# A change to a kernel

A Trainium2 kernel in Tile. Each change is traced through the code before it is run; then its result is given, and at the end why.

## The inputs

From the reference program:

~~~python
kernel_name = 'mk_flamingo_gated_d4_seqx_r4_ef3dc3'
~~~

The reference program's inputs, by name, type and shape:

~~~text
x: float32 [8, 256, 256]
ctx_1024: float32 [8, 256, 256]
mask_1x1xSxS2_bk1: bool [1, 1, 256, 256]
mask_BxS2_bf0: bool [8, 256]
g_xattn: float32 [4]
g_ffn: float32 [4]
L0_xattn_Wq: float32 [256, 256]
L0_xattn_Wk: float32 [256, 256]
L0_xattn_Wv: float32 [256, 256]
L0_xattn_Wo: float32 [256, 256]
L0_ffn_Wr: float32 [256, 8]
L0_ffn_br: float32 [8]
L0_ffn_W_up: float32 [4, 256, 682]
L0_ffn_b_up: float32 [4, 682]
L0_ffn_W_down: float32 [8, 682, 256]
L0_ffn_b_down: float32 [8, 256]
L1_xattn_Wq_w: float32 [256, 256]
L1_xattn_Wq_b: float32 [256]
L1_xattn_Wk_w: float32 [256, 256]
L1_xattn_Wk_b: float32 [256]
L1_xattn_Wv_w: float32 [256, 256]
L1_xattn_Wv_b: float32 [256]
L1_xattn_Wo_w: float32 [256, 256]
L1_xattn_Wo_b: float32 [256]
L1_ffn_rhs: float32 [256, 256]
L2_xattn_wq: float32 [256, 256]
L2_xattn_bq: float32 [256]
L2_xattn_wk: float32 [256, 256]
L2_xattn_bk: float32 [256]
L2_xattn_wv: float32 [256, 256]
L2_xattn_bv: float32 [256]
L2_xattn_wo: float32 [256, 256]
L2_xattn_bo: float32 [256]
L2_ffn_w1_w: float32 [1024, 256]
L2_ffn_w1_s: float32 [1024]
L2_ffn_w2_w: float32 [1024, 256]
L2_ffn_w2_s: float32 [1024]
L2_ffn_h1_w: float32 [1024, 1024]
L2_ffn_h1_s: float32 [1024]
L2_ffn_h2_w: float32 [1024, 1024]
L2_ffn_h2_s: float32 [1024]
L2_ffn_w3_w: float32 [256, 1024]
L2_ffn_w3_s: float32 [256]
L3_xattn_Wq: float32 [256, 256]
L3_xattn_bq: float32 [256]
L3_xattn_Wkv: float32 [256, 512]
L3_xattn_bkv: float32 [512]
L3_xattn_Wo: float32 [256, 256]
L3_xattn_bo: float32 [256]
L3_ffn_router_w: float32 [8, 256]
L3_ffn_w1: float32 [8, 256, 1024]
L3_ffn_w2: float32 [8, 1024, 256]
~~~

## The kernel

This version passes the check below. Parts that the changes do not touch are left out, as marked.

~~~python
from contextlib import ExitStack
import numpy as np
import concourse.bass as bass
import concourse.tile as tile
from concourse import mybir
from concourse.masks import make_identity
from concourse._compat import with_exitstack
F32 = mybir.dt.float32
BF16 = mybir.dt.bfloat16
I32 = mybir.dt.int32
U8 = mybir.dt.uint8
AF = mybir.ActivationFunctionType
ALU = mybir.AluOpType
AX = mybir.AxisListType
PSUM = bass.MemoryType.PSUM
P = 128
B, S, D = 8, 256, 256
N = B * S
NT = N // P
H, DK = 16, 16
HP = 32
NG = 4
E = 8
F0 = 682
F0C = [(c * P, min(P, F0 - c * P)) for c in range((F0 + P - 1) // P)]
TOPK0 = N // E
HID = 1024
CAP3 = int(1.25 * N / E * 2)
R_KEYMASK = DK
R_MAX = DK + 1
BIG = -1.0e30
RND = 12582912.0
@with_exitstack
def flamingo_kernel(ctx: ExitStack, tc: tile.TileContext, a: dict, out: bass.AP):
    nc = tc.nc
    const = ctx.enter_context(tc.tile_pool(name="const", bufs=1))
    xp = ctx.enter_context(tc.tile_pool(name="x", bufs=1))
    wp = ctx.enter_context(tc.tile_pool(name="w_attn", bufs=1))
    fw = ctx.enter_context(tc.tile_pool(name="w_ffn", bufs=2))
    lp = ctx.enter_context(tc.tile_pool(name="ln", bufs=2))
    ps_s = ctx.enter_context(tc.tile_pool(name="ps_s", bufs=2, space=PSUM))
    ps_m = ctx.enter_context(tc.tile_pool(name="ps_m", bufs=2, space=PSUM))
    ps_o = ctx.enter_context(tc.tile_pool(name="ps_o", bufs=2, space=PSUM))
    def psum_s(name):
        return ps_s.tile([P, 2, 2, 256], F32, tag="s", name=name)
    def psum_m(name):
        return ps_m.tile([P, 512], F32, tag="m", name=name)
    def psum_o(name):
        return ps_o.tile([P, 512], F32, tag="o", name=name)
    x_t = []
    for i in range(NT):
        t = xp.tile([P, D], F32, tag=f"x{i}", name=f"x{i}")
        nc.sync.dma_start(out=t, in_=a["x"][i * P : (i + 1) * P, :])
        x_t.append(t)
    ident = const.tile([P, P], F32, tag="ident", name="ident")
    make_identity(nc, ident)
    ident_b = const.tile([P, P], BF16, tag="ident_b", name="ident_b")
    nc.vector.tensor_copy(ident_b, ident)
    ones_b = const.tile([P, P], BF16, tag="ones_b", name="ones_b")
    nc.vector.memset(ones_b, 1.0)
    ones_f = const.tile([P, P], F32, tag="ones_f", name="ones_f")
    nc.vector.memset(ones_f, 1.0)
    tri_b = const.tile([P, P], BF16, tag="tri_b", name="tri_b")
    nc.gpsimd.affine_select(
        out=tri_b, in_=ones_b, compare_op=ALU.is_gt, fill=0.0, base=0,
        pattern=[[1, P]], channel_multiplier=-1,
    )
    desc = const.tile([P, E], F32, tag="desc", name="desc")
    nc.gpsimd.iota(desc, pattern=[[-1, E]], base=E, channel_multiplier=0, allow_small_or_imprecise_dtypes=True)
    tg = const.tile([P, 8], F32, tag="tg", name="tg")
    nc.scalar.dma_start(out=tg, in_=a["gates"].partition_broadcast(P))
    nc.scalar.activation(tg, tg, AF.Tanh)
    lnT = [xp.tile([P, 2, 512], F32, tag=f"lnT{i}", name=f"lnT{i}") for i in range(4)]
    def load_attn(l):
        w = {}
        for n, rows, cols in (("wq", 2, NG * P), ("wk", 2, NG * P), ("wv", 2, D), ("wo", NG, D)):
            w[n] = wp.tile([P, rows, cols], F32, tag=n, name=f"{n}{l}")
            nc.sync.dma_start(out=w[n], in_=a[f"{n}{l}"].rearrange("(c p) n -> p c n", p=P))
        for n in ("qb", "kb"):
            w[n] = wp.tile([P, NG], F32, tag=n, name=f"{n}{l}")
            nc.sync.dma_start(out=w[n], in_=a[f"{n}{l}"])
        if l > 0:
            for n in ("vb", "ob"):
                w[n] = wp.tile([1, D], F32, tag=n, name=f"{n}{l}")
                nc.sync.dma_start(out=w[n], in_=a[f"{n}{l}"])
        return w
    w_att = load_attn(0)
    ctxT = []
    for b in range(B):
        t = xp.tile([P, 2, S], F32, tag=f"ctxT{b}", name=f"ctxT{b}")
        nc.scalar.dma_start(
            out=t, in_=a["ctxT"][:, b * S : (b + 1) * S].rearrange("(c p) n -> p c n", p=P)
        )
        ctxT.append(t)
    mb0, mb0T = [const.tile([P, 2, 256], BF16, tag=n, name=n) for n in ("mb0", "mb0T")]
    nan0 = const.tile([P, S], F32, tag="nan0", name="nan0")
    for dst, n in ((mb0, "mask0"), (mb0T, "mask0T")):
        u = lp.tile([P, 2, 256], U8, tag="mask_u8", name=f"{n}_u8")
        nc.scalar.dma_start(out=u, in_=a[n].rearrange("(t p) k -> p t k", p=P))
        if n == "mask0T":
            m01 = lp.tile([P, 2, 256], BF16, tag="mask_b", name="mask_b", bufs=1)
            nc.vector.tensor_copy(m01, u)
            ps = psum_m("masked0")[:, 0:S]
            for kt in range(2):
                nc.tensor.matmul(ps, ones_b, m01[:, kt, :], start=(kt == 0), stop=(kt == 1))
            nc.vector.tensor_scalar(nan0, ps, float(S), None, ALU.is_lt)
        nc.vector.tensor_scalar(dst, u, BIG, None, ALU.mult)
    nc.vector.reciprocal(nan0, nan0)
    nc.vector.tensor_scalar(nan0, nan0, 0.0, None, ALU.mult)
    u2 = const.tile([P, B, S], U8, tag="mask2_u8", name="mask2_u8")
    nc.scalar.dma_start(out=u2, in_=a["mask2"].partition_broadcast(P))
    nan2 = const.tile([P, B], F32, tag="nan2", name="nan2")
    nc.vector.tensor_reduce(nan2, u2, axis=AX.X, op=ALU.min)
    nc.vector.tensor_scalar(nan2, nan2, -1.0, 1.0, ALU.mult, ALU.add)
    nc.vector.reciprocal(nan2, nan2)
    nc.vector.tensor_scalar(nan2, nan2, 0.0, None, ALU.mult)
    emask = const.tile([1, P], BF16, tag="emask", name="emask")
    nc.vector.memset(emask, 0.0)
    nc.vector.memset(emask.rearrange("p (j r) -> p j r", r=HP)[:, :, R_KEYMASK], 1.0)
    sel = const.tile([P, 4, HP], F32, tag="sel", name="sel")
    nc.vector.tensor_copy(
        sel,
        ident.rearrange("p (j r) -> p j r", r=HP)[:, :, DK : DK + 1].to_broadcast([P, 4, HP]),
    )
    nms = [const.tile([P, 2, NG, P], F32, tag=f"nm{k}", name=f"nm{k}") for k in range(2)]
    for nm in nms:
        nc.gpsimd.memset(nm, 0.0)
    def layernorm(n, each=None):
        mv = lp.tile([P, NT, 2], F32, tag="ln_mv", name=f"mv{n}")
        for i in range(NT):
            st = lp.tile([P, 6], F32, tag="ln_st", name=f"st{n}_{i}", bufs=4)
            nc.vector.bn_stats(st, x_t[i])
            nc.vector.bn_aggr(mv[:, i, :], st)
        rs = lp.tile([P, NT], F32, tag="ln_rs", name=f"rs{n}")
        nc.vector.tensor_scalar(rs, mv[:, :, 1], 1e-5, None, ALU.add)
        nc.scalar.activation(rs, rs, AF.Sqrt)
        nc.vector.reciprocal(rs, rs)
        for b in range(B):
            if each is None:
                ps = psum_m(f"lnps{n}_{b}").rearrange("p (c t n) -> p c t n", c=2, t=2)
            for t in range(2):
                i = 2 * b + t
                xn = lp.tile([P, D], F32, tag="xn", name=f"xn{n}_{i}", bufs=3)
                nc.vector.tensor_scalar(
                    xn, x_t[i], mv[:, i, 0:1], rs[:, i : i + 1], ALU.subtract, ALU.mult
                )
                if each is not None:
                    each(i, xn)
                    continue
                for c in range(2):
                    nc.tensor.transpose(ps[:, c, t, :], xn[:, c * P : (c + 1) * P], ident)
            if each is None:
                nc.scalar.copy(
                    lnT[b // 2][:, :, (b % 2) * S : (b % 2 + 1) * S],
                    ps.rearrange("p c t n -> p c (t n)"),
                )
    @with_exitstack
    def attention(ctx, l, mode, w):
        ap2 = ctx.enter_context(tc.tile_pool(name=f"attn{l}", bufs=2))
        sm = ctx.enter_context(tc.tile_pool(name=f"attn_small{l}", bufs=2))
        if mode == "head":
            sp = ctx.enter_context(tc.tile_pool(name=f"scores{l}", bufs=6))
        else:
            ep = ctx.enter_context(tc.tile_pool(name=f"exps{l}", bufs=2))
        Vs = [ap2.tile([P, 2, H, HP], F32, tag=f"V{k}", bufs=1, name=f"V{l}_{k}") for k in range(2)]
        for V in Vs:
            nc.gpsimd.memset(V[:, :, :, DK:], 0.0)
            if mode == "key":
                nc.gpsimd.memset(V[:, :, :, DK : DK + 1], 1.0)
        def project(b):
            xb = lnT[b // 2][:, :, (b % 2) * S : (b % 2 + 1) * S]
            qT = ap2.tile([P, NG, S], F32, tag="qT", name=f"qT{l}_{b}")
            kT = ap2.tile([P, NG, S], F32, tag="kT", name=f"kT{l}_{b}")
            V = Vs[b % 2]
            masked = l == 2
            if masked:
                mrow = sm.tile([1, S], BF16, tag="mrow", name=f"mrow{b}")
                nc.vector.tensor_scalar(mrow, u2[0:1, b, :], BIG, None, ALU.mult)
            for g in range(NG):
                ps = psum_m(f"qk{l}_{b}_{g}")
                for c in range(2):
                    nc.tensor.matmul(
# ... lines 183 to 185 left out
                for c in range(2):
                    nc.tensor.matmul(
                        ps[:, S:], w["wk"][:, c, g * P : (g + 1) * P], ctxT[b][:, c, :],
                        start=(c == 0), stop=(c == 1 and not masked),
                    )
                if masked:
                    nc.tensor.matmul(
                        ps[:, S:], emask, mrow, start=False, stop=True
                    )
                nc.scalar.activation(qT[:, g, :], ps[:, 0:S], AF.Identity, bias=w["qb"][:, g : g + 1])
                nc.vector.tensor_scalar(kT[:, g, :], ps[:, S:], w["kb"][:, g : g + 1], None, ALU.add)
            ps = psum_m(f"v{l}_{b}").rearrange("p (t n) -> p t n", t=2)
            for t in range(2):
# ... lines 199 to 207 left out
        def units():
            return [(g, jp) for g in range(NG) for jp in range(2)]
# ... lines 210 to 234 left out
        def put_maxima(b, qT):
            nm = nms[b % 2]
            for gp in range(2):
                ps = psum_m(f"nmT{l}_{b}_{gp}")
                for k in range(4):
                    nc.tensor.transpose(
                        ps[:, k * P : (k + 1) * P], nm[:, k % 2, 2 * gp + k // 2, :], ident
                    )
                q2 = qT[:, 2 * gp : 2 * gp + 2, :].rearrange("p g n -> p (g n)")
                nc.vector.tensor_tensor(q2, q2, ps, ALU.add)
        def scores(b, g, jp, qT, kT, rows):
            ps = psum_s(f"sc{l}_{b}_{g}_{jp}")
            masked = mode == "key" and l == 0
# ... lines 248 to 262 left out
            return ps
        def weighted(po, g, heads, v_of, e_of, cols=slice(0, S)):
            for kt in range(2):
                for j in heads:
                    nc.tensor.matmul(
                        po[j * HP : (j + 1) * HP, g % 2, cols], v_of(j, kt), e_of(j, kt),
                        start=(kt == 0), stop=(kt == 1),
                    )
        def psum_av(b, gp):
            return psum_o(f"av{l}_{b}_{gp}").rearrange("p (g n) -> p g n", g=2)
        def finish(b, oT):
            po = psum_m(f"po{l}_{b}").rearrange("p (t n) -> p t n", t=2)
            for t in range(2):
                for g in range(NG):
                    nc.tensor.matmul(
                        po[:, t, :], oT[:, g, t * P : (t + 1) * P], w["wo"][:, g, :],
                        start=(g == 0), stop=(g == NG - 1 and l == 0),
                    )
                if l > 0:
                    nc.tensor.matmul(po[:, t, :], ones_f[0:1, :], w["ob"], start=False, stop=True)
                xi = x_t[2 * b + t]
                nc.vector.scalar_tensor_tensor(xi, po[:, t, :], tg[:, l : l + 1], xi, ALU.mult, ALU.add)
        def out_tile(b):
            return ap2.tile([P, NG, S], F32, tag="oT", name=f"oT{l}_{b}")
        def key_first(b):
            qT, kT, V = project(b)
            maxima(b, qT, kT)
            return qT, kT, V
        def key_second(b, qT, kT, V):
# ... lines 292 to 294 left out
            def second(g, jp, e):
# ... lines 296 to 302 left out
                if g % 2 == 1 and jp == 1:
# ... lines 304 to 307 left out
                    r = sm.tile([P, 2 * S], F32, tag="rden", name=f"rden{l}_{b}_{g}")
# ... lines 309 to 318 left out
            for g, jp in units():
                ps = scores(b, g, jp, qT, kT, R_MAX + 1)
                e = ep.tile([P, 2, 2, 256], F32, tag="e", name=f"e{l}_{b}_{g}_{jp}")
# ... lines 322 to 327 left out
        def head_first(b):
            qT, kT, V = project(b)
            sc = {
                (qh, kt): sp.tile([P, H, P], F32, tag="sc", name=f"sc{l}_{b}_{qh}_{kt}")
# ... lines 332 to 340 left out
            for (qh, kt), s in sc.items():
                m = sm.tile([P, P], F32, tag="hm", name=f"hm{l}_{b}_{qh}_{kt}")
# ... lines 343 to 345 left out
                z = sm.tile([P, P], F32, tag="hz", name=f"hz{l}_{b}_{qh}_{kt}")
# ... lines 347 to 364 left out
        def query_first(b):
            return project(b)
        def query_second(b, qT, kT, V):
            oT = out_tile(b)
            po = {}
            def second(g, jp, e, v):
                if g % 2 == 0 and jp == 0:
                    po[0] = psum_av(b, g // 2)
                weighted(
                    po[0], g, (2 * jp, 2 * jp + 1),
                    lambda j, kt: v[:, j % 2, kt, :],
                    lambda j, kt: e[:, j % 2, kt, :],
                )
                if g % 2 == 1 and jp == 1:
                    nc.scalar.copy(oT[:, g - 1 : g + 1, :], po[0])
            last = None
            for g, jp in units():
                ps = scores(b, g, jp, qT, kT, DK)
                h = 4 * g + 2 * jp
                e = ep.tile([P, 2, 2, 256], F32, tag="e", name=f"e{l}_{b}_{g}_{jp}")
                m = sm.tile([P, 2, 2], F32, tag="qm", name=f"qm{l}_{b}_{g}_{jp}")
                z = sm.tile([P, 2, 2], F32, tag="qz", name=f"qz{l}_{b}_{g}_{jp}")
                v = sm.tile([P, 2, 2, HP], F32, tag="qv", name=f"qv{l}_{b}_{g}_{jp}")
# ... lines 388 to 405 left out
        first, second_ = {
            "key": (key_first, key_second),
            "head": (head_first, head_second),
            "query": (query_first, query_second),
        }[mode]
# ... lines 411 to 415 left out
    sm = rt = big = None
    def open_ffn(stack, l):
        nonlocal sm, rt, big
        sm = stack.enter_context(tc.tile_pool(name=f"ffn_small{l}", bufs=2))
        rt = stack.enter_context(tc.tile_pool(name=f"route{l}", bufs=1))
        big = stack.enter_context(tc.tile_pool(name=f"hidden{l}", bufs=2))
    def router(l, w_name, b_name):
        wr = sm.tile([P, 2, E], F32, tag="wr", name=f"wr{l}")
        nc.sync.dma_start(out=wr, in_=a[w_name].rearrange("(c p) e -> p c e", p=P))
        ps = psum_m(f"lg{l}")[:, 0 : NT * E].rearrange("p (t e) -> p t e", e=E)
        for i in range(NT):
            for c in range(2):
                nc.tensor.matmul(
                    ps[:, i, :], lnT[i // 4][:, c, (i % 4) * P : (i % 4 + 1) * P], wr[:, c, :],
                    start=(c == 0), stop=(c == 1),
                )
        pr = rt.tile([P, NT, E], F32, tag="pr", name=f"pr{l}")
        if b_name is not None:
            br = sm.tile([P, E], F32, tag="br", name=f"br{l}")
            nc.sync.dma_start(out=br, in_=a[b_name].partition_broadcast(P))
            nc.vector.tensor_tensor(pr, ps, br.unsqueeze(1).to_broadcast([P, NT, E]), ALU.add)
        else:
            nc.vector.tensor_copy(pr, ps)
        m = rt.tile([P, NT], F32, tag="rm", name=f"rm{l}")
        nc.vector.tensor_reduce(m, pr, axis=AX.X, op=ALU.max)
        nc.vector.tensor_tensor(pr, pr, bc_e(m), ALU.subtract)
        nc.scalar.activation(pr, pr, AF.Exp)
        nc.vector.tensor_reduce(m, pr, axis=AX.X, op=ALU.add)
        nc.vector.reciprocal(m, m)
        nc.vector.tensor_tensor(pr, pr, bc_e(m), ALU.mult)
        return pr
    def bc_e(m):
        return m.unsqueeze(2).to_broadcast([P, NT, E])
    def bc_t(m):
        return m.unsqueeze(1).to_broadcast([P, NT, E])
    def counts_before(name, oh):
        cum = rt.tile([P, NT, E], BF16, tag="cum", name=f"cum{name}")
        nc.vector.memset(cum[:, 0, :], 0.0)
        for i in range(1, NT):
            nc.vector.tensor_tensor(cum[:, i, :], cum[:, i - 1, :], oh[:, i - 1, :], ALU.add)
        ps = psum_m(f"before{name}")[:, 0 : NT * E]
        nc.tensor.matmul(ps, tri_b, oh.rearrange("p t e -> p (t e)"), start=True, stop=False)
        nc.tensor.matmul(ps, ones_b, cum.rearrange("p t e -> p (t e)"), start=False, stop=True)
        return ps.rearrange("p (t e) -> p t e", e=E)
    def count_all(name, oh):
        c = rt.tile([P, E], BF16, tag="cnt", name=f"cnt{name}", bufs=2)
        with nc.allow_low_precision(reason="counts up to 16 are exact"):
            nc.vector.tensor_reduce(c, oh.rearrange("p t e -> p e t"), axis=AX.X, op=ALU.add)
        ps = psum_m(f"count{name}")[:, 0:E]
        nc.tensor.matmul(ps, ones_b, c, start=True, stop=True)
        return ps
    @with_exitstack
    def ffn0(ctx, l):
        open_ffn(ctx, 0)
        pr = router(0, "Wr0", "br0")
        th = rt.tile([P, E], I32, tag="th", name="th")
        nc.vector.memset(th, 0)
        for bit in range(29, -1, -1):
            cand = rt.tile([P, E], I32, tag="cand", name=f"cand{bit}", bufs=2)
            nc.vector.tensor_scalar(cand, th, 1 << bit, None, ALU.bitwise_or)
            ge = rt.tile([P, NT, E], BF16, tag="ge", name=f"ge{bit}", bufs=2)
            nc.vector.tensor_tensor(ge, pr, bc_t(cand.bitcast(F32)), ALU.is_ge)
            ps = count_all(f"_{bit}", ge)
            take = rt.tile([P, E], I32, tag="take", name=f"take{bit}", bufs=2)
            nc.vector.tensor_scalar(take, ps, float(TOPK0), float(1 << bit), ALU.is_ge, ALU.mult)
            nc.vector.tensor_tensor(th, th, take, ALU.bitwise_or)
        thf = th.bitcast(F32)
        sel = rt.tile([P, NT, E], BF16, tag="ge", name="sel", bufs=2)
        eq = rt.tile([P, NT, E], BF16, tag="eq", name="eq")
        nc.vector.tensor_tensor(sel, pr, bc_t(thf), ALU.is_gt)
        nc.vector.tensor_tensor(eq, pr, bc_t(thf), ALU.is_equal)
        ps = count_all("_gt", sel)
        need = rt.tile([P, E], F32, tag="need", name="need")
        nc.vector.tensor_scalar(need, ps, -1.0, float(TOPK0), ALU.mult, ALU.add)
        rank = counts_before("_eq", eq)
        gate = rt.tile([P, NT, E], F32, tag="gate", name="gate0")
        nc.vector.tensor_tensor(gate, rank, bc_t(need), ALU.is_lt)
        nc.vector.tensor_tensor(gate, gate, eq, ALU.mult)
        nc.vector.tensor_tensor(gate, gate, sel, ALU.add)
        nc.vector.tensor_tensor(gate, gate, pr, ALU.mult)
        nc.vector.tensor_scalar(gate, gate, tg[:, 4:5], None, ALU.mult)
        bd = sm.tile([E, D], F32, tag="bd", name="bd")
        nc.sync.dma_start(out=bd, in_=a["bd0"])
        for q in range(4):
            ps = psum_m(f"gT{q}")
            gT = sm.tile([E, 512], F32, tag="gT", name=f"gT{q}", bufs=1)
            for k in range(4):
                nc.tensor.transpose(ps[0:E, k * P : (k + 1) * P], gate[:, 4 * q + k, :], ident)
            nc.scalar.copy(gT, ps[0:E, :])
            for k in range(4):
                po = psum_o(f"gb{q}_{k}")[:, 0:D]
                nc.tensor.matmul(po, gT[:, k * P : (k + 1) * P], bd, start=True, stop=True)
                xi = x_t[4 * q + k]
                nc.vector.tensor_tensor(xi, xi, po, ALU.add)
        bu = sm.tile([P, 4, len(F0C)], F32, tag="bu", name="bu")
        nc.sync.dma_start(out=bu, in_=a["bu0"])
        def up(g, hf, wu):
            mid = big.tile([P, len(F0C), 1024], F32, tag="big", name=f"mid{g}_{hf}")
            for fc, (f0, fn) in enumerate(F0C):
                ps = psum_s(f"up{g}_{hf}_{fc}").rearrange("p a b n -> p a (b n)")
                for tb in range(2):
                    for c in range(2):
                        nc.tensor.matmul(
                            ps[:fn, tb, :], wu[:, c, f0 : f0 + fn], lnT[2 * hf + tb][:, c, :],
                            start=(c == 0), stop=(c == 1),
                        )
                nc.scalar.activation(
                    mid[:fn, fc, :], ps[:fn].rearrange("p a n -> p (a n)"), AF.Silu,
                    bias=bu[:fn, g, fc : fc + 1],
                )
            return mid
        def down(g, hf, mid, wd):
            for k in range(8):
                i = 8 * hf + k
                po = psum_o(f"dn{g}_{i}").rearrange("p (e n) -> p e n", e=2)
                for e in range(2):
                    for fc, (f0, fn) in enumerate(F0C):
                        nc.tensor.matmul(
                            po[:, e, :], mid[:fn, fc, k * P : (k + 1) * P], wd[e][:fn, fc, :],
                            start=(fc == 0), stop=(fc == len(F0C) - 1),
                        )
                for e in range(2):
                    nc.vector.scalar_tensor_tensor(
                        x_t[i], po[:, e, :], gate[:, i, 2 * g + e : 2 * g + e + 1], x_t[i],
                        ALU.mult, ALU.add,
                    )
        last = None
        for g in range(4):
            wu = fw.tile([P, 2, F0], F32, tag="wa", name=f"wu{g}")
            nc.sync.dma_start(out=wu, in_=a["wu0"][g].rearrange("(c p) f -> p c f", p=P))
            wd = []
            for e in range(2):
                t = fw.tile([P, len(F0C), D], F32, tag="wb", bufs=3, name=f"wd{g}_{e}")
# ... lines 549 to 559 left out
    def quantise(name, dst, src, scale_out):
        nc.vector.tensor_reduce(scale_out, src, axis=AX.X, op=ALU.max, apply_absolute_value=True)
        nc.vector.tensor_scalar(scale_out, scale_out, 1e-12, 1.0 / 127.0, ALU.max, ALU.mult)
        r = sm.tile([P, 1], F32, tag="qr", name=f"qr{name}", bufs=4)
        nc.vector.reciprocal(r, scale_out)
        t = sm.tile([P, D], F32, tag="qt", name=f"qt{name}")
        nc.vector.tensor_scalar(t, src, r, RND, ALU.mult, ALU.add)
        nc.vector.tensor_scalar(t, t, RND, 127.0, ALU.subtract, ALU.min)
        nc.vector.tensor_scalar(dst, t, -127.0, None, ALU.max)
    @with_exitstack
    def ffn1(ctx, n):
        open_ffn(ctx, 1)
        rT = sm.tile([P, 2, D], F32, tag="rT", name="rT", bufs=1)
        nc.sync.dma_start(out=rT, in_=a["rhs1T"].rearrange("(c p) n -> p c n", p=P))
        rq = sm.tile([P, 2, D], BF16, tag="rq", name="rq", bufs=1)
        rsc = sm.tile([P, 2], F32, tag="rsc", name="rsc", bufs=1)
        for c in range(2):
            quantise(f"r{c}", rq[:, c, :], rT[:, c, :], rsc[:, c : c + 1])
        rqT = sm.tile([P, 2, D], BF16, tag="rqT", name="rqT", bufs=1)
        for c in range(2):
            ps = ps_m.tile([P, 2, P], BF16, tag="m", name=f"rqT{c}")
# ... lines 581 to 583 left out
        sb = sm.tile([P, D], F32, tag="sb", name="sb1", bufs=1)
        ps = psum_m("sb1")[:, 0:D]
        for c in range(2):
            dg = sm.tile([P, P], F32, tag="dg", name=f"dg{c}")
# ... lines 588 to 590 left out
        def each(i, xn):
            xq = sm.tile([P, D], BF16, tag="xq", name=f"xq{i}")
            sc = sm.tile([P, 1], F32, tag="xsc", name=f"xsc{i}", bufs=4)
            quantise(f"x{i}", xq, xn, sc)
            ps = ps_m.tile([P, 2, P], BF16, tag="m", name=f"xqT{i}")
            for c in range(2):
                nc.tensor.transpose(ps[:, c, :], xq[:, c * P : (c + 1) * P], ident_b)
            xqT = sm.tile([P, 2, P], BF16, tag="xqT", name=f"xqTs{i}")
            nc.scalar.copy(xqT, ps)
            po = psum_o(f"f1_{i}")[:, 0:D]
            for c in range(2):
                nc.tensor.matmul(po, xqT[:, c, :], rqT[:, c, :], start=(c == 0), stop=(c == 1))
            t = sm.tile([P, D], F32, tag="qo", name=f"qo{i}")
            nc.vector.scalar_tensor_tensor(t, po, sc, sb, ALU.mult, ALU.mult)
            nc.gpsimd.tensor_tensor(x_t[i], x_t[i], t, ALU.add)
        layernorm(n, each)
    @with_exitstack
    def ffn2(ctx, l):
        open_ffn(ctx, 2)
        scl = sm.tile([P, 4, 8], F32, tag="scl", name="scl", bufs=1)
        nc.sync.dma_start(out=scl, in_=a["s2"])
        s3 = sm.tile([P, D], F32, tag="sb", name="s3", bufs=1)
        nc.sync.dma_start(out=s3, in_=a["s2_3"].partition_broadcast(P))
        nc.vector.tensor_scalar(s3, s3, tg[:, 6:7], None, ALU.mult)
        w3 = fw.tile([P, 8, D], F32, tag="wb", bufs=3, name="w3")
        nc.sync.dma_start(out=w3, in_=a["w3_2T"].rearrange("(c p) n -> p c n", p=P))
        def product(name, wt, cols, kc, rhs):
            ps = psum_s(name).rearrange("p a b n -> p a (b n)")
            for tb in range(2):
                for c in range(kc):
                    nc.tensor.matmul(
                        ps[:, tb, :], wt[:, c, cols * P : (cols + 1) * P], rhs(c, tb),
                        start=(c == 0), stop=(c == kc - 1),
                    )
            return ps.rearrange("p a n -> p (a n)")
        for hf in range(2):
            hs = big.tile([P, 8, 1024], F32, tag="big", name=f"h0_{hf}")
            ln = lambda c, tb: lnT[2 * hf + tb][:, c, :]
            w1 = fw.tile([P, 2, HID], F32, tag="wa", name=f"w1_{hf}")
            nc.sync.dma_start(out=w1, in_=a["w1_2T"].rearrange("(c p) n -> p c n", p=P))
            w2 = fw.tile([P, 2, HID], F32, tag="wb", bufs=3, name=f"w2_{hf}")
            nc.sync.dma_start(out=w2, in_=a["w2_2T"].rearrange("(c p) n -> p c n", p=P))
            for fc in range(8):
                p1 = product(f"w1_{hf}_{fc}", w1, fc, 2, ln)
                nc.scalar.activation(hs[:, fc, :], p1, AF.Silu, scale=scl[:, 0, fc : fc + 1])
                p2 = product(f"w2_{hf}_{fc}", w2, fc, 2, ln)
                nc.vector.scalar_tensor_tensor(
                    hs[:, fc, :], p2, scl[:, 1, fc : fc + 1], hs[:, fc, :], ALU.mult, ALU.mult
                )
            for k, wn in ((2, "h1_2T"), (3, "h2_2T")):
                hd = big.tile([P, 8, 1024], F32, tag="big", name=f"{wn}_{hf}")
                for q in range(4):
                    wt = fw.tile([P, 8, 256], F32, tag="wa", name=f"{wn}_{hf}_{q}")
                    nc.sync.dma_start(
                        out=wt, in_=a[wn][:, q * 256 : (q + 1) * 256].rearrange("(c p) n -> p c n", p=P)
                    )
                    for f in range(2):
                        fc = 2 * q + f
                        src = hs
                        ps = product(
                            f"{wn}p_{hf}_{fc}", wt, f, 8,
                            lambda c, tb: src[:, c, tb * 512 : (tb + 1) * 512],
                        )
                        nc.scalar.activation(hd[:, fc, :], ps, AF.Gelu, scale=scl[:, k, fc : fc + 1])
                hs = hd
            for k in range(8):
                i = 8 * hf + k
                po = psum_o(f"w3_{i}")[:, 0:D]
                for c in range(8):
                    nc.tensor.matmul(
                        po, hs[:, c, k * P : (k + 1) * P], w3[:, c, :], start=(c == 0), stop=(c == 7)
                    )
                t = sm.tile([P, D], F32, tag="qo", name=f"f2o{i}")
                nc.vector.tensor_tensor(t, po, s3, ALU.mult)
                nc.gpsimd.tensor_tensor(x_t[i], x_t[i], t, ALU.add)
    @with_exitstack
    def ffn3(ctx, l):
        open_ffn(ctx, 3)
        pr = router(3, "Wr3T", None)
        oh, top = [], []
        for k in range(2):
            m = rt.tile([P, NT], F32, tag=f"top{k}", name=f"top{k}")
            nc.vector.tensor_reduce(m, pr, axis=AX.X, op=ALU.max)
            f = rt.tile([P, NT, E], F32, tag="first", name=f"first{k}")
            nc.vector.tensor_tensor(f, pr, bc_e(m), ALU.is_equal)
            nc.vector.tensor_tensor(f, f, bc_t(desc), ALU.mult)
            fm = rt.tile([P, NT], F32, tag="fm", name=f"fm{k}")
            nc.vector.tensor_reduce(fm, f, axis=AX.X, op=ALU.max)
            o = rt.tile([P, NT, E], BF16, tag=f"oh{k}", name=f"oh{k}")
            nc.vector.tensor_tensor(o, f, bc_e(fm), ALU.is_equal)
            if k == 0:
                nc.vector.scalar_tensor_tensor(pr, o, -2.0, pr, ALU.mult, ALU.add)
            oh.append(o)
            top.append(m)
        den = rt.tile([P, NT], F32, tag="fm", name="den")
        nc.vector.tensor_tensor(den, top[0], top[1], ALU.add)
        nc.vector.reciprocal(den, den)
        nc.vector.tensor_scalar(den, den, tg[:, 7:8], None, ALU.mult)
        gate = rt.tile([P, NT, E], F32, tag="gate", name="gate3")
        for k in range(2):
            g = gate if k == 0 else rt.tile([P, NT, E], F32, tag="first", name="gk")
            nc.vector.tensor_tensor(top[k], top[k], den, ALU.mult)
            pos = counts_before(f"_k{k}", oh[k])
            nc.vector.tensor_scalar(g, pos, float(CAP3), None, ALU.is_lt)
            nc.vector.tensor_tensor(g, g, oh[k], ALU.mult)
            nc.vector.tensor_tensor(g, g, bc_e(top[k]), ALU.mult)
            if k == 1:
                nc.vector.tensor_tensor(gate, gate, g, ALU.add)
        def up(e, hf, w1):
            h = big.tile([P, 8, 1024], F32, tag="big", name=f"h3_{e}_{hf}")
            for fc in range(8):
                ps = psum_s(f"u3_{e}_{hf}_{fc}").rearrange("p a b n -> p a (b n)")
                for tb in range(2):
                    for c in range(2):
                        nc.tensor.matmul(
                            ps[:, tb, :], w1[:, c, fc * P : (fc + 1) * P], lnT[2 * hf + tb][:, c, :],
                            start=(c == 0), stop=(c == 1),
                        )
                nc.scalar.activation(h[:, fc, :], ps.rearrange("p a n -> p (a n)"), AF.Gelu)
            return h
        def down(e, hf, h, w2):
            for k in range(8):
                i = 8 * hf + k
                po = psum_o(f"d3_{e}_{i}")[:, 0:D]
                for fc in range(8):
                    nc.tensor.matmul(
                        po, h[:, fc, k * P : (k + 1) * P], w2[:, fc, :], start=(fc == 0), stop=(fc == 7)
                    )
                nc.vector.scalar_tensor_tensor(
                    x_t[i], po, gate[:, i, e : e + 1], x_t[i], ALU.mult, ALU.add
                )
                if e == E - 1:
                    nc.sync.dma_start(out=out[i * P : (i + 1) * P, :], in_=x_t[i])
        last = None
        for e in range(E):
            w1 = fw.tile([P, 2, HID], F32, tag="wa", name=f"w1e{e}")
            nc.sync.dma_start(out=w1, in_=a["w1_3"][e].rearrange("(c p) n -> p c n", p=P))
            w2 = fw.tile([P, 8, D], F32, tag="wb", bufs=3, name=f"w2e{e}")
            nc.sync.dma_start(out=w2, in_=a["w2_3"][e].rearrange("(c p) n -> p c n", p=P))
            for hf in range(2):
                h = up(e, hf, w1)
                if last is not None:
                    down(*last)
                last = (e, hf, h, w2)
        down(*last)
    for l, mode in enumerate(("key", "head", "key", "query")):
        layernorm(2 * l)
        attention(l, mode, w_att)
        if l < 3:
            w_att = load_attn(l + 1)
        if l != 1:
            layernorm(2 * l + 1)
        (ffn0, ffn1, ffn2, ffn3)[l](2 * l + 1)
def _padded_heads(w):
    o = np.zeros((w.shape[0], H, HP), w.dtype)
    o[:, :, :DK] = w.reshape(-1, H, DK)
    return o.reshape(w.shape[0], H * HP)
def _padded_bias(b, one):
    o = np.zeros((H, HP), np.float32)
    if b is not None:
        o[:, :DK] = b.reshape(H, DK)
    o[:, one] = 1.0
    return o.reshape(NG, 4 * HP).T
def _layout(i):
    f = {k: np.asarray(v) for k, v in i.items()}
# ... lines 756 to 765 left out
    p = "L1_xattn_"
    attn.append(tuple(t for n in "qkvo" for t in (f[f"{p}W{n}_w"].T, f[f"{p}W{n}_b"])))
    p = "L2_xattn_"
    attn.append(tuple(t for n in "qkvo" for t in (f[f"{p}w{n}"].T, f[f"{p}b{n}"])))
    p = "L3_xattn_"
    wkv, bkv = f[p + "Wkv"], f[p + "bkv"]
    attn.append(
        (f[p + "Wq"], f[p + "bq"], wkv[:, :D], bkv[:D], wkv[:, D:], bkv[D:], f[p + "Wo"], f[p + "bo"])
    )
# ... lines 775 to 785 left out
    d["rhs1T"] = f["L1_ffn_rhs"].T
    for n in ("w1", "w2", "h1", "h2", "w3"):
        d[f"{n}_2T"] = f[f"L2_ffn_{n}_w"].T
    d["s2"] = np.stack(
# ... lines 790 to 795 left out
def kernel(**inputs):
# ... lines 797 to 800 left out
    for name, v in _layout(inputs).items():
        arrays[f"in_{name}_dram"] = v
        args[name] = nc.dram_tensor(
            f"in_{name}_dram", v.shape, mybir.dt.from_np(v.dtype), kind="ExternalInput"
        ).ap()
    out = nc.dram_tensor("out_dram", (N, D), F32, kind="ExternalOutput").ap()
# ... lines 807 to 811 left out
~~~

## The check

Each version is built for the chip and then run in the instruction-level simulator with its race detector on. The run must end, and the outputs must be finite and agree with the reference within bounds. A version can fail by a data race, a semaphore race, a deadlock, NaN or inf, wrong values, a read of memory that it has not written, or a refusal by the build. The simulator fills memory that was never written with NaN and refuses most reads of bytes that still belong to an earlier tile. Tile gives a tile its slot at its first write; tiles of one tag take their slots in the order in which the code first writes them, while other ready work may be reordered; a deadlock over slots is found when the kernel is built. The race detector takes semaphore waits and drains, with what follows from them, as order. Queue order serves between TensorE's matmuls and transposes, except in the row-tile case below; on another engine it does not order a compute instruction's write after an earlier compute instruction's read, whatever the distance. It also counts as data races, when nothing orders them, two engines on one PSUM bank and 32-partition quadrant, reads included; two matmuls from different row tiles of one tiling mode into one bank and quadrant; and two Pool instructions in which different Q7 cores both read or both write the same 16 partitions, the cores being counted from each operand's start partition. A wait on an engine's compute instruction covers its earlier compute instructions. Most reads of SBUF or PSUM bytes last written under another tensor's name are refused, padding included.

## Change 1, to the kernel above

~~~diff
--- before.py
+++ after.py
@@ -26,6 +26,7 @@
 TOPK0 = N // E
 HID = 1024
 CAP3 = int(1.25 * N / E * 2)
+B3 = (2 * N + E * 255) // 256
 R_KEYMASK = DK
 R_MAX = DK + 1
 BIG = -1.0e30
@@ -41,6 +42,7 @@
     ps_s = ctx.enter_context(tc.tile_pool(name="ps_s", bufs=2, space=PSUM))
     ps_m = ctx.enter_context(tc.tile_pool(name="ps_m", bufs=2, space=PSUM))
     ps_o = ctx.enter_context(tc.tile_pool(name="ps_o", bufs=2, space=PSUM))
+    dram = ctx.enter_context(tc.tile_pool(name="rows", bufs=1, space=bass.MemoryType.DRAM))
     def psum_s(name):
         return ps_s.tile([P, 2, 2, 256], F32, tag="s", name=name)
     def psum_m(name):
@@ -67,6 +69,10 @@
     )
     desc = const.tile([P, E], F32, tag="desc", name="desc")
     nc.gpsimd.iota(desc, pattern=[[-1, E]], base=E, channel_multiplier=0, allow_small_or_imprecise_dtypes=True)
+    part = const.tile([P, 1], I32, tag="part", name="part")
+    nc.gpsimd.iota(part, pattern=[[0, 1]], base=0, channel_multiplier=1)
+    iota_b = const.tile([P, P], BF16, tag="iota_b", name="iota_b")
+    nc.gpsimd.iota(iota_b, pattern=[[1, P]], base=0, channel_multiplier=0, allow_small_or_imprecise_dtypes=True)
     tg = const.tile([P, 8], F32, tag="tg", name="tg")
     nc.scalar.dma_start(out=tg, in_=a["gates"].partition_broadcast(P))
     nc.scalar.activation(tg, tg, AF.Tanh)
@@ -125,7 +131,7 @@
     nms = [const.tile([P, 2, NG, P], F32, tag=f"nm{k}", name=f"nm{k}") for k in range(2)]
     for nm in nms:
         nc.gpsimd.memset(nm, 0.0)
-    def layernorm(n, each=None):
+    def layernorm(n, each=None, rows=None):
         mv = lp.tile([P, NT, 2], F32, tag="ln_mv", name=f"mv{n}")
         for i in range(NT):
             st = lp.tile([P, 6], F32, tag="ln_st", name=f"st{n}_{i}", bufs=4)
@@ -147,6 +153,8 @@
                 if each is not None:
                     each(i, xn)
                     continue
+                if rows is not None:
+                    nc.sync.dma_start(out=rows[i * P : (i + 1) * P, :], in_=xn)
                 for c in range(2):
                     nc.tensor.transpose(ps[:, c, t, :], xn[:, c * P : (c + 1) * P], ident)
             if each is None:
@@ -464,6 +472,17 @@
         ps = psum_m(f"count{name}")[:, 0:E]
         nc.tensor.matmul(ps, ones_b, c, start=True, stop=True)
         return ps
+    def split3(name, src, shape):
+        parts = []
+        for k in range(3):
+            h = rt.tile(shape, BF16, tag=f"sp{k}", name=f"{name}{k}")
+            nc.vector.tensor_copy(h, src)
+            parts.append(h)
+            if k < 2:
+                d = rt.tile(shape, F32, tag="sp_rest", name=f"{name}r{k}", bufs=2)
+                nc.vector.tensor_tensor(d, src, h, ALU.subtract)
+                src = d
+        return parts
     @with_exitstack
     def ffn0(ctx, l):
         open_ffn(ctx, 0)
@@ -664,83 +683,205 @@
                 nc.vector.tensor_tensor(t, po, s3, ALU.mult)
                 nc.gpsimd.tensor_tensor(x_t[i], x_t[i], t, ALU.add)
     @with_exitstack
-    def ffn3(ctx, l):
+    def ffn3(ctx, l, rows):
         open_ffn(ctx, 3)
-        pr = router(3, "Wr3T", None)
-        oh, top = [], []
-        for k in range(2):
-            m = rt.tile([P, NT], F32, tag=f"top{k}", name=f"top{k}")
-            nc.vector.tensor_reduce(m, pr, axis=AX.X, op=ALU.max)
-            f = rt.tile([P, NT, E], F32, tag="first", name=f"first{k}")
-            nc.vector.tensor_tensor(f, pr, bc_e(m), ALU.is_equal)
-            nc.vector.tensor_tensor(f, f, bc_t(desc), ALU.mult)
-            fm = rt.tile([P, NT], F32, tag="fm", name=f"fm{k}")
-            nc.vector.tensor_reduce(fm, f, axis=AX.X, op=ALU.max)
-            o = rt.tile([P, NT, E], BF16, tag=f"oh{k}", name=f"oh{k}")
-            nc.vector.tensor_tensor(o, f, bc_e(fm), ALU.is_equal)
-            if k == 0:
-                nc.vector.scalar_tensor_tensor(pr, o, -2.0, pr, ALU.mult, ALU.add)
-            oh.append(o)
-            top.append(m)
-        den = rt.tile([P, NT], F32, tag="fm", name="den")
-        nc.vector.tensor_tensor(den, top[0], top[1], ALU.add)
-        nc.vector.reciprocal(den, den)
-        nc.vector.tensor_scalar(den, den, tg[:, 7:8], None, ALU.mult)
-        gate = rt.tile([P, NT, E], F32, tag="gate", name="gate3")
-        for k in range(2):
-            g = gate if k == 0 else rt.tile([P, NT, E], F32, tag="first", name="gk")
-            nc.vector.tensor_tensor(top[k], top[k], den, ALU.mult)
-            pos = counts_before(f"_k{k}", oh[k])
-            nc.vector.tensor_scalar(g, pos, float(CAP3), None, ALU.is_lt)
-            nc.vector.tensor_tensor(g, g, oh[k], ALU.mult)
-            nc.vector.tensor_tensor(g, g, bc_e(top[k]), ALU.mult)
-            if k == 1:
-                nc.vector.tensor_tensor(gate, gate, g, ALU.add)
-        def up(e, hf, w1):
-            h = big.tile([P, 8, 1024], F32, tag="big", name=f"h3_{e}_{hf}")
-            for fc in range(8):
-                ps = psum_s(f"u3_{e}_{hf}_{fc}").rearrange("p a b n -> p a (b n)")
-                for tb in range(2):
+        acc = dram.tile([N + P, D], F32, tag="acc3", name="acc3")
+        for i in range(NT):
+            nc.scalar.dma_start(out=acc[i * P : (i + 1) * P, :], in_=x_t[i])
+        HB = 2 * B3
+        with tc.tile_pool(name="pairs3", bufs=1) as pp:
+            tok_i = pp.tile([P, NT, 2], I32, tag="tok_i", name="tok1_i")
+            tok = pp.tile([P, NT, 2], BF16, tag="tok", name="tok1")
+            nc.gpsimd.iota(tok_i, pattern=[[P, NT], [0, 2]], base=1, channel_multiplier=1)
+            nc.vector.tensor_scalar(tok_i[:, :, 0], tok_i[:, :, 0], 4, None, ALU.logical_shift_right)
+            nc.vector.tensor_scalar(tok_i[:, :, 1], tok_i[:, :, 1], 15, None, ALU.bitwise_and)
+            nc.vector.tensor_copy(tok, tok_i)
+            iota_h = pp.tile([P, HB], F32, tag="iota_h", name="iota_h")
+            nc.gpsimd.iota(iota_h, pattern=[[1, HB]], base=0, channel_multiplier=0, allow_small_or_imprecise_dtypes=True)
+            pr = router(3, "Wr3T", None)
+            oh, top = [], []
+            for k in range(2):
+                m = rt.tile([P, NT], F32, tag=f"top{k}", name=f"top{k}")
+                nc.vector.tensor_reduce(m, pr, axis=AX.X, op=ALU.max)
+                f = rt.tile([P, NT, E], F32, tag="f3", name=f"first{k}")
+                nc.vector.tensor_tensor(f, pr, bc_e(m), ALU.is_equal)
+                nc.vector.tensor_tensor(f, f, bc_t(desc), ALU.mult)
+                fm = rt.tile([P, NT], F32, tag="fm", name=f"fm{k}")
+                nc.vector.tensor_reduce(fm, f, axis=AX.X, op=ALU.max)
+                o = rt.tile([P, NT, E], BF16, tag=f"oh{k}", name=f"oh{k}")
+                nc.vector.tensor_tensor(o, f, bc_e(fm), ALU.is_equal)
+                if k == 0:
+                    nc.vector.scalar_tensor_tensor(pr, o, -2.0, pr, ALU.mult, ALU.add)
+                oh.append(o)
+                top.append(m)
+            den = rt.tile([P, NT], F32, tag="fm", name="den")
+            nc.vector.tensor_tensor(den, top[0], top[1], ALU.add)
+            nc.vector.reciprocal(den, den)
+            nc.vector.tensor_scalar(den, den, tg[:, 7:8], None, ALU.mult)
+            n_k = rt.tile([P, 2, E], F32, tag="n_k", name="n_k")
+            for k in range(2):
+                nc.vector.tensor_copy(n_k[:, k, :], count_all(f"_k{k}", oh[k]))
+            nb_i = rt.tile([P, E], I32, tag="nb_i", name="nb_i")
+            nc.vector.scalar_tensor_tensor(nb_i, n_k[:, 0, :], 255.0, n_k[:, 1, :], ALU.add, ALU.add)
+            nc.vector.tensor_scalar(nb_i, nb_i, 8, None, ALU.logical_shift_right)
+            nb = rt.tile([P, E], F32, tag="nb", name="nb")
+            nc.vector.tensor_copy(nb, nb_i)
+            end = rt.tile([P, E], F32, tag="end", name="end")
+            nc.vector.tensor_copy(end, nb)
+            for e in range(1, E):
+                nc.vector.tensor_tensor(end[:, e : e + 1], end[:, e : e + 1], end[:, e - 1 : e], ALU.add)
+            ended = pp.tile([1, B3, E], F32, tag="ended", name="ended")
+            nc.vector.tensor_tensor(
+                ended, end[0:1].unsqueeze(1).to_broadcast([1, B3, E]),
+                iota_h[0:1, 0:B3].unsqueeze(2).to_broadcast([1, B3, E]), ALU.is_le,
+            )
+            be = rt.tile([1, B3], F32, tag="be", name="be")
+            nc.vector.tensor_reduce(be, ended, axis=AX.X, op=ALU.add)
+            be_i = rt.tile([1, B3], I32, tag="be_i", name="be_i")
+            nc.vector.tensor_scalar(be_i, be, float(E - 1), None, ALU.min)
+            base = rt.tile([P, 2, E], F32, tag="base", name="base")
+            nc.vector.tensor_tensor(base[:, 0, :], end, nb, ALU.subtract)
+            nc.vector.tensor_scalar(base[:, 0, :], base[:, 0, :], 256.0, None, ALU.mult)
+            nc.vector.tensor_tensor(base[:, 1, :], base[:, 0, :], n_k[:, 0, :], ALU.add)
+            slot = rt.tile([P, 2, NT], F32, tag="slot", name="slot")
+            gate = rt.tile([P, 2, NT], F32, tag="gate", name="gate3")
+            for k in range(2):
+                pos = counts_before(f"_k{k}", oh[k])
+                w = rt.tile([P, NT, E], F32, tag="f3", name=f"pos{k}")
+                nc.vector.tensor_tensor(w, pos, oh[k], ALU.mult)
+                nc.vector.tensor_reduce(slot[:, k, :], w, axis=AX.X, op=ALU.add)
+                g = gate[:, k, :]
+                nc.vector.tensor_scalar(g, slot[:, k, :], float(CAP3), None, ALU.is_lt)
+                nc.vector.tensor_tensor(g, g, top[k], ALU.mult)
+                nc.vector.tensor_tensor(g, g, den, ALU.mult)
+                w = rt.tile([P, NT, E], F32, tag="f3", name=f"base{k}")
+                nc.vector.tensor_tensor(w, bc_t(base[:, k, :]), oh[k], ALU.mult)
+                b = rt.tile([P, NT], F32, tag="fm", name=f"b{k}")
+                nc.vector.tensor_reduce(b, w, axis=AX.X, op=ALU.add)
+                nc.vector.tensor_tensor(slot[:, k, :], slot[:, k, :], b, ALU.add)
+            slot_i = rt.tile([P, 2 * NT], I32, tag="slot_i", name="slot_i")
+            nc.vector.tensor_copy(slot_i, slot.rearrange("p k t -> p (k t)"))
+            hb_i = rt.tile([P, 2 * NT], I32, tag="hb_i", name="hb_i")
+            nc.vector.tensor_scalar(hb_i, slot_i, 7, None, ALU.logical_shift_right)
+            nc.vector.tensor_scalar(slot_i, slot_i, P - 1, None, ALU.bitwise_and)
+            hb, place = [rt.tile([P, 2 * NT], F32, tag=n, name=n) for n in ("hb", "place")]
+            nc.vector.tensor_copy(hb, hb_i)
+            nc.vector.tensor_copy(place, slot_i)
+            SH = [P, 2 * NT, HB]
+            inb = pp.tile(SH, BF16, tag="inb", name="inb")
+            nc.vector.tensor_tensor(
+                inb, iota_h.unsqueeze(1).to_broadcast(SH), hb.unsqueeze(2).to_broadcast(SH), ALU.is_equal
+            )
+            vals = pp.tile([P, 2 * NT, 5, HB], BF16, tag="vals", name="vals3")
+            parts = split3("g3", gate.rearrange("p k t -> p (k t)"), [P, 2 * NT])
+            for v in range(2):
+                for k in range(2):
+                    h = slice(k * NT, (k + 1) * NT)
+                    nc.gpsimd.tensor_tensor(
+                        vals[:, h, v, :], inb[:, h, :], tok[:, :, v : v + 1].to_broadcast([P, NT, HB]), ALU.mult
+                    )
+            for v in range(3):
+                nc.vector.tensor_tensor(
+                    vals[:, :, 2 + v, :], inb, parts[v].unsqueeze(2).to_broadcast(SH), ALU.mult
+                )
+            ps = psum_o("lists3")[:, 0 : 5 * HB]
+            for j in range(2 * NT):
+                at = rt.tile([P, P], BF16, tag="at", name=f"at{j}", bufs=4)
+                nc.vector.tensor_scalar(at, iota_b, place[:, j : j + 1], None, ALU.is_equal)
+                nc.tensor.matmul(
+                    ps, at, vals[:, j].rearrange("p v h -> p (v h)"), start=(j == 0), stop=(j == 2 * NT - 1)
+                )
+            lists = rt.tile([P, 5, HB], F32, tag="lists", name="lists3")
+            nc.vector.tensor_copy(lists.rearrange("p v h -> p (v h)"), ps)
+        num = rt.tile([P, HB], F32, tag="num", name="num")
+        nc.vector.scalar_tensor_tensor(num, lists[:, 0, :], 16.0, lists[:, 1, :], ALU.mult, ALU.add)
+        nc.vector.tensor_scalar(num, num, 1.0, None, ALU.subtract)
+        src = rt.tile([P, HB], I32, tag="src", name="src3")
+        nc.vector.tensor_scalar(src, num, 0.0, None, ALU.max)
+        spare = rt.tile([P, 1], F32, tag="spare", name="spare")
+        nc.vector.tensor_scalar(spare, part, float(N + 1), None, ALU.add)
+        empty = rt.tile([P, HB], F32, tag="empty", name="empty")
+        nc.vector.tensor_scalar(empty, num, 0.0, spare, ALU.is_lt, ALU.mult)
+        dst = rt.tile([P, HB], I32, tag="dst", name="dst3")
+        nc.vector.tensor_tensor(dst, num, empty, ALU.add)
+        sg = rt.tile([P, HB], F32, tag="sg", name="sg3")
+        nc.vector.tensor_tensor(sg, lists[:, 2, :], lists[:, 3, :], ALU.add)
+        nc.vector.tensor_tensor(sg, sg, lists[:, 4, :], ALU.add)
+        def fetch(j):
+            e = nc.values_load(be_i[0:1, j : j + 1], engines=[mybir.EngineType.SP], min_val=0, max_val=E - 1)
+            w1 = fw.tile([P, 2, HID], F32, tag="wa", name=f"w1b{j}")
+            nc.sync.dma_start(
+                out=w1, in_=a["w1_3"][bass.ds(e, 1)].rearrange("o (c p) n -> p (o c) n", p=P)
+            )
+            w2 = fw.tile([P, 8, D], F32, tag="wb", bufs=3, name=f"w2b{j}")
+            nc.sync.dma_start(
+                out=w2, in_=a["w2_3"][bass.ds(e, 1)].rearrange("o (c p) n -> p (o c) n", p=P)
+            )
+            return w1, w2
+        def gather(j):
+            gT = big.tile([P, 2, 256], F32, tag="gT", name=f"g3T{j}")
+            for k in range(2):
+                s = 2 * j + k
+                xg = sm.tile([P, D], F32, tag="xg", name=f"x3g{s}", bufs=4)
+                nc.gpsimd.indirect_dma_start(
+                    out=xg, out_offset=None, in_=rows[:, :],
+                    in_offset=bass.IndirectOffsetOnAxis(ap=src[:, s : s + 1], axis=0),
+                )
+                ps = psum_m(f"g3Tp{s}")[:, 0:D].rearrange("p (c n) -> p c n", c=2)
+                for c in range(2):
+                    nc.tensor.transpose(ps[:, c, :], xg[:, c * P : (c + 1) * P], ident)
+                nc.vector.tensor_copy(gT[:, :, k * P : (k + 1) * P], ps)
+            return gT
+        def up(j, gT, w1):
+            h = big.tile([P, 8, 256], F32, tag="h3", name=f"h3_{j}")
+            for q in range(2):
+                ps = psum_s(f"u3_{j}_{q}").rearrange("p a b n -> p (a b) n")
+                for f in range(4):
+                    fc = 4 * q + f
                     for c in range(2):
                         nc.tensor.matmul(
-                            ps[:, tb, :], w1[:, c, fc * P : (fc + 1) * P], lnT[2 * hf + tb][:, c, :],
-                            start=(c == 0), stop=(c == 1),
+                            ps[:, f, :], w1[:, c, fc * P : (fc + 1) * P], gT[:, c, :], start=(c == 0), stop=(c == 1)
                         )
-                nc.scalar.activation(h[:, fc, :], ps.rearrange("p a n -> p (a n)"), AF.Gelu)
+                nc.scalar.activation(h[:, 4 * q : 4 * q + 4, :], ps, AF.Gelu)
             return h
-        def down(e, hf, h, w2):
-            for k in range(8):
-                i = 8 * hf + k
-                po = psum_o(f"d3_{e}_{i}")[:, 0:D]
+        def down(j, h, w2):
+            for k in range(2):
+                s = 2 * j + k
+                po = psum_o(f"d3_{s}")[:, 0:D]
                 for fc in range(8):
                     nc.tensor.matmul(
                         po, h[:, fc, k * P : (k + 1) * P], w2[:, fc, :], start=(fc == 0), stop=(fc == 7)
                     )
-                nc.vector.scalar_tensor_tensor(
-                    x_t[i], po, gate[:, i, e : e + 1], x_t[i], ALU.mult, ALU.add
-                )
-                if e == E - 1:
-                    nc.sync.dma_start(out=out[i * P : (i + 1) * P, :], in_=x_t[i])
+                y = sm.tile([P, D], F32, tag="y", name=f"y3_{s}", bufs=4)
+                nc.vector.tensor_scalar(y, po, sg[:, s : s + 1], None, ALU.mult)
+                nc.gpsimd.indirect_dma_start(
+                    out=acc[:, :], out_offset=bass.IndirectOffsetOnAxis(ap=dst[:, s : s + 1], axis=0),
+                    in_=y, in_offset=None, compute_op=ALU.add,
+                )
         last = None
-        for e in range(E):
-            w1 = fw.tile([P, 2, HID], F32, tag="wa", name=f"w1e{e}")
-            nc.sync.dma_start(out=w1, in_=a["w1_3"][e].rearrange("(c p) n -> p c n", p=P))
-            w2 = fw.tile([P, 8, D], F32, tag="wb", bufs=3, name=f"w2e{e}")
-            nc.sync.dma_start(out=w2, in_=a["w2_3"][e].rearrange("(c p) n -> p c n", p=P))
-            for hf in range(2):
-                h = up(e, hf, w1)
-                if last is not None:
-                    down(*last)
-                last = (e, hf, h, w2)
+        for j in range(B3):
+            w1, w2 = fetch(j)
+            h = up(j, gather(j), w1)
+            if last is not None:
+                down(*last)
+            last = (j, h, w2)
         down(*last)
+        for q in range(4):
+            (nc.sync, nc.scalar)[q % 2].dma_start(
+                out=out[q * 512 : (q + 1) * 512, :], in_=acc[q * 512 : (q + 1) * 512, :]
+            )
+    rows3 = dram.tile([N, D], F32, tag="rows3", name="rows3")
     for l, mode in enumerate(("key", "head", "key", "query")):
         layernorm(2 * l)
         attention(l, mode, w_att)
         if l < 3:
             w_att = load_attn(l + 1)
         if l != 1:
-            layernorm(2 * l + 1)
-        (ffn0, ffn1, ffn2, ffn3)[l](2 * l + 1)
+            layernorm(2 * l + 1, rows=rows3 if l == 3 else None)
+        if l == 3:
+            ffn3(7, rows3)
+        else:
+            (ffn0, ffn1, ffn2)[l](2 * l + 1)
 def _padded_heads(w):
     o = np.zeros((w.shape[0], H, HP), w.dtype)
     o[:, :, :DK] = w.reshape(-1, H, DK)
~~~

### Trace

1. The hunks in order.
 - Constant `B3 = (2*N + E*255)//256`.
 - DRAM pool `rows`, bufs=1.
 - `const` tiles `part` [P,1] I32 and `iota_b` [P,P] BF16, both by Pool iota.
 - `layernorm` gains `rows`: a sync DMA of each `xn` to `rows[i*P:(i+1)*P]`.
 - `split3`: tags `sp0..sp2`, plus `sp_rest` with bufs=2, all in `rt`.
 - `ffn3` is rewritten: `acc` [N+P, D] in DRAM, pool `pairs3`, routing tiles in `rt` (tags `f3`, `fm`, `top0/1`, `oh0/1`, `slot`, `gate`, ...), one `psum_o` for `lists3`, gathers by indirect DMA, blocks of 256 slots, scatter with add into `acc`, then `acc` to `out`.
 - `rows3` is made before the main loop, which calls `ffn3(7, rows3)`.

2. Constants. 2N = 4096 and E*255 = 2040, so 6136//256 = 23 = `B3`, and `HB` = 46. Each expert uses ceil(n_e/256) blocks. Their sum is at most floor(6136/256) = 23, so the blocks fit. `lists3` has 5*46 = 230 fp32 columns, inside one 2 KiB bank. `psum_o` keeps its two slots, so PSUM stays at 4+2+2 = 8 banks.

3. `rows3`. Do the gathers read rows that were written? `layernorm(7, rows=rows3)` writes i = 0..15, rows 0 to 2047. `src = max(num, 0)` has num at most 2047. The `xn` tag has bufs=3, and the DMA is one more reader for Tile to track. This closes on the loop over `b` and `t`, which covers all 16 tiles.

4. Token numbers. `tok_i` = 128t + p + 1, from 1 to 2048. The high part `>> 4` is at most 128 and the low part at most 15, both exact in BF16. `num` = 16*hi + lo - 1, which gives the token, or -1 for an empty slot. The one-hot `at` puts at most one pair in each (place, half block). Closed.

5. Expert of a block. `ended` compares `end[e] <= j`, and its sum is the index of the first expert not ended. `min(E-1)` covers unused blocks. `values_load` bounds it to 0..7 on SP, the queue that issues `w1` and `w2`. Closed.

6. New operands and engines. Pool works on `vals`, `inb`, `tok` and `iota`, all SBUF; none is PSUM. The PSUM reads of `pos`, the counts and `lists3` are on Vector, each with one PSUM input. Shifts and masks are on I32 tiles with integer immediates. The reduction into BF16 in `count_all` stays inside `allow_low_precision`. The scatter with `compute_op=ALU.add` is issued from gpsimd, where the Trainium skill's DMA page places accumulating DMAs. None of these is refused by what is printed.

7. Space. `big` goes from two tiles of 32 KiB to two of 2 KiB plus two of 8 KiB. `pairs3` adds about 19 KiB (`vals` 14720 B, `inb` 2944 B, the rest near 1 KiB). The total shrinks in this phase.

8. Tags of `rt`, opened by `rt = stack.enter_context(tc.tile_pool(name=f"route{l}", bufs=1))`. Every tag without its own `bufs` has one slot. In code order:
 - tag `fm`: `fm0`, `fm1`, `den`, `b0`, `b1`.
 - tag `f3`: `first0`, `first1`, `pos0`, `base0`, `pos1`, `base1`.
 - tag `cum`: `cum_k0`, `cum_k1`.
 Question: is each tile's last reader before the next tile of its tag is needed?

9. First selection loop. `fm0` is read by the `is_equal` that makes `oh0`, then `fm1` takes the slot. `fm1` is read for `oh1`, then `den` is written by `nc.vector.tensor_tensor(den, top[0], top[1], ALU.add)`. `first0` is done before `first1`, and `first1` before `pos0`. `cum_k0` is last read by the k=0 matmul, before `cum_k1`. These close.

10. Second loop, k=0. `pos0` is written and reduced into `slot[:, 0, :]`. Then `nc.vector.tensor_tensor(g, g, den, ALU.mult)` reads `den`. Then `base0` takes the `f3` slot. Then `b = rt.tile([P, NT], F32, tag="fm", name=f"b{k}")` and `nc.vector.tensor_reduce(b, w, axis=AX.X, op=ALU.add)`: this is the first write of `b0`, and it needs the only `fm` slot, which `den` holds.

11. Who still reads `den`? At k=1 the same line `nc.vector.tensor_tensor(g, g, den, ALU.mult)` runs with g = `gate[:, 1, :]`. So `den` is released only after a k=1 instruction, and `b0` waits for that release.

12. Can the scheduler bring that k=1 read forward past the blocked `b0`? Its `g` comes from `nc.vector.tensor_scalar(g, slot[:, k, :], float(CAP3), None, ALU.is_lt)`, with slot[:, 1, :] reduced from `w` = `pos1`. `pos1` has tag `f3`, one slot, and comes after `base0` in the code. `base0` is released only after its reader, the reduce that writes `b0`. The ring is: `b0` waits on the release of `den`, which waits on the k=1 product, which waits on `pos1`, which waits on the release of `base0`, which waits on the write of `b0`. Writing `pos1` before `base0` is barred, since tiles of one tag are first written in code order. The ring has no way out on any schedule.

13. Check that the old code had no such ring. It also gave `den` the tag `fm`, but allocated nothing more under `fm` afterwards; its `gk` used tag `first`. The new `b{k}` is what asks for the slot. No `bufs=` is given at `den` or `b`, so the count is 1.

14. Remaining places: `acc`. Rows 0 to 2047 are written from `x_t`. Rows 2048 to 2175 are written by no line. An empty slot has `dst` = -1 + N + 1 + p = 2048 + p. At least 5888 - 4096 = 1792 slots are empty, so the adding scatter reads never-written rows. The Trainium skill's DMA page says that an accumulate reads its destination. `out` copies only rows 0 to 2047, so the values there are unaffected.

15. Duplicates in one scatter. A block holds one expert, and a token's two experts differ because `pr` drops by 2 at its first choice. Spare rows differ by partition. Indices in one DMA are therefore unique. Successive scatters all name `acc[:, :]`, so Tile orders them by semaphores. Closed.

16. Block loop slots. `wb` has three slots and `w2` of block j-1 is used while block j loads; `w1` has two. `h3` has two slots, with `down(*last)` following `up`. `xg` and `y` have four. No ring there.

17. Weighing. The unwritten spare rows would matter, if at all, only when the kernel runs. The ring over `fm` and `f3` stands in the slot scheduling at build, is certain on every schedule, and is met before any simulation. The forecast is a deadlock reported by the build, with `b0` waiting for the slot of `den`.

Verdict before the run: it deadlocks (chance of passing: 3 in 100).

### Result

The version deadlocked.

~~~text
DeadlockException: Deadlock detected!
Tile b0_12067 (needed by I-12068, InstTensorReduce from kernel.py::760) is waiting for a slot of tag 'fm' of pool 'route3' (bufs=1); all of that tag's slots are held by den_11998.
Tile pos1_12090 (needed by I-12091, InstTensorTensor from kernel.py::751) is waiting for a slot of tag 'f3' of pool 'route3' (bufs=1); all of that tag's slots are held by base0_12065.
Tile w1b2_12386 (needed by I-12387, InstDMACopy from kernel.py::813) is waiting for a slot of tag 'wa' of pool 'w_ffn' (bufs=2); all of that tag's slots are held by w1b0_12254, w1b1_12306.
If the tiles on a line above must be live at the same time, raise bufs= for their tag or give some of them another tag.
  line 948, in kernel: with tile.TileContext(nc) as tc:
~~~

## Trying a fix

Steps 10 to 13 found this ring: b0_12067 waits on the fm slot of den_11998, and pos1_12090 on the f3 slot of base0_12065. w1b2_12386 likely waits only because the blocks stall behind it. Giving den its own tag opens it; step 14's unwritten rows get a write.

~~~diff
--- before.py
+++ after.py
@@ -687,4 +687,5 @@
         open_ffn(ctx, 3)
         acc = dram.tile([N + P, D], F32, tag="acc3", name="acc3")
+        nc.scalar.dma_start(out=acc[N : N + P, :], in_=x_t[0])
         for i in range(NT):
             nc.scalar.dma_start(out=acc[i * P : (i + 1) * P, :], in_=x_t[i])
@@ -715,5 +716,5 @@
                 oh.append(o)
                 top.append(m)
-            den = rt.tile([P, NT], F32, tag="fm", name="den")
+            den = rt.tile([P, NT], F32, tag="den", name="den")
             nc.vector.tensor_tensor(den, top[0], top[1], ALU.add)
             nc.vector.reciprocal(den, den)
~~~

With den apart, b0 follows fm1, whose readers precede it, so base0 is released to pos1 and the blocks can start. The extra tag costs 64 bytes of data per partition. The spare rows now hold finite values before any accumulate, and out never copies them. What remains is risk never yet simulated: the indirect DMAs, the 23 register loads and the slot arithmetic, so a hidden second fault is possible, but a pass is more likely. Chance of passing: 77 in 100.

The patched version passed the check.

The run confirms that the patched version builds and passes; it was not run on a chip. The patch cures the ring at build and gives up no part of the change. It adds one slot of 64 bytes of data per partition and one DMA into `acc`.

## Why change 1 failed

The deciding rule is the check's text: a slot is given at first write, and tiles of one tag are first written in code order, so `pos1` cannot overtake `base0`, whatever other ready work is reordered.

Before the change these lines were protected because no tile of tag `fm` followed `den`. Its slot could stay held through both trips of the second loop with nothing waiting for it.

On a chip. The build stops while the instructions are being ordered, so no program exists and nothing reaches a chip.

The trace in hindsight. The forecast was right, and by the reported cause. Steps 10 to 12 decided it, and step 13 rightly finds that the old code asked for no `fm` tile after `den`.

The failing build stopped before any read of rows 2048 to 2175 of `acc`, and the patched version writes them first. Step 14 is right that `out` copies only rows 0 to 2047.

To carry over. When a rewritten loop allocates a tile under a tag whose slots may all be held, check whether the earlier tiles of that tag are still read later in the code, and whether those reads depend on the new tile, by data or through the slots of another tag.
